# A change to a kernel

A Trainium2 kernel in raw Bass. Each change is traced through the code before it is run; then its result is given, and at the end why.

## The inputs

The reference program's inputs, by name, type and shape:

~~~text
L0_attn_x: float16 [4, 512, 512]
L0_attn_Wq: float16 [512, 512]
L0_attn_Wk: float16 [512, 128]
L0_attn_Wv: float16 [512, 128]
L0_attn_Wo: float16 [512, 512]
L0_ffn_SU_ug: float32 [512]
L0_ffn_SU_dp: float32 [2048]
L0_ffn_Wscale_ug: float32 [4096]
L0_ffn_Wscale_dp: float32 [512]
L0_ffn_W_up: float32 [2048, 512]
L0_ffn_W_gate: float32 [2048, 512]
L0_ffn_W_down: float32 [512, 2048]
L1_attn_Wq: float32 [384, 512]
L1_attn_Wk: float32 [384, 512]
L1_attn_Wv: float32 [384, 512]
L1_attn_Wo: float32 [512, 384]
L1_attn_Wb: float32 [6, 512]
L1_attn_Wa: float32 [6, 512]
L1_attn_Wg: float32 [384, 512]
L1_attn_conv_q: float32 [384, 4]
L1_attn_conv_k: float32 [384, 4]
L1_attn_conv_v: float32 [384, 4]
L1_attn_o_norm_w: float32 [64]
L1_attn_A_log: float32 [6]
L1_attn_dt_bias: float32 [6]
L1_ffn_up_weight: float32 [2048, 512]
L1_ffn_down_weight: float32 [512, 2048]
L1_ffn_up_scale: float32 [2048]
L1_ffn_down_scale: float32 [512]
L1_ffn_output_scale: float32 [1]
~~~

## The kernel

This version passes the check below. Parts that the changes do not touch are left out, as marked.

~~~python
import concourse.bass as bass
from concourse import mybir
from contextlib import ExitStack
F32 = mybir.dt.float32
F16 = mybir.dt.float16
I32 = mybir.dt.int32
ALU = mybir.AluOpType
ACT = mybir.ActivationFunctionType
AX = mybir.AxisListType
P = 128
B, T, D = 4, 512, 512
KT = D // P
TT = T // P
NT = B * TT
NH, NKV = 32, 8
G = NH // NKV
DH = D // NH
# ... lines 18 to 24 left out
NU = B * NKV
STEPS = SC // 2
BSTEPS = NKV * STEPS
LAG = 9
SLOTS = 4
OT = KT + 1
# ... lines 31 to 36 stand in the diff
PREP = -2
DN_AT = (49, 51, 52, 53, 55, 57, 58, 59, 60, 61, 62, 63, 65, 66, 67, 68)
DN_PAIR_AT = (16, 18, 19, 22, 23) + tuple(range(25, 41)) + tuple(range(41, 62, 2))
ABS_AT = tuple(9 + 3 * ft // 4 for ft in range(FT))
# ... lines 41 to 51 stand in the diff
        b, m = t // BSTEPS, t % BSTEPS
        if 0 <= t - PREP - 2 < NCH * KT:
            order.append(("ug", t - PREP - 2))
        if b and m < FFN_STEP and m % 8 == 0:
            order.append(("down", (b - 1) * TT + m // 8))
        if b < B and m >= FFN_STEP:
            order.append(("gu", b, m - FFN_STEP))
    return {k: n for n, k in enumerate(order)}
# ... lines 60 to 74 left out
def misc_order():
    order = [("k", 0), ("q", 0), ("v", 0), ("sum", 0)]
    for t in range(TEND):
        b, m = t // BSTEPS, t % BSTEPS
        if t % STEPS == 0 and 0 < t <= NU * STEPS:
            order.append(("mT", t // STEPS - 1))
        if t in TURN_STEP:
            order.append(("xnT", KT + TURN_STEP.index(t)))
        if t > 0 and t % 4 == (PREP + 1) % 4 and (t - PREP) // 4 < NCH:
            order.append(("sum", (t - PREP) // 4))
        if t in DN_AT:
            order.append(("dn", DN_AT.index(t)))
        if t % 16 == Q_STEP and t // 16 + 1 < NU // 2:
            order.append(("q", t // 16 + 1))
        if m == V_STEP and b + 1 < B:
# ... lines 90 to 97 stand in the diff
    rows = ctx.enter_context(nc.sbuf_tensor("rows", [P, KT * B * T], F16))
    W = {"ug_hi": both[:, 0:KT * 2 * INTER].rearrange("p (k n) -> p k n", k=KT),
         "ug_lo": both[:, KT * 2 * INTER:].rearrange("p (k n) -> p k n", k=KT),
         "xnT": rows[:, :].rearrange("p (k n) -> p k n", k=KT)}
    n1, n2 = 2 * KT * NW1, 2 * KT * NW1 + KT * 2048
    n3 = n2 + HT * D
    W["w1"] = both[:, 0:n1].rearrange("p (i k n) -> p i k n", i=2, k=KT)
    W["up"] = both[:, n1:n2].rearrange("p (k n) -> p k n", k=KT)
    W["down"] = both[:, n2:n3].rearrange("p (k n) -> p k n", k=HT)
# ... lines 107 to 112 stand in the diff
                    ("pw", 2), ("ipw", 2), ("un", 1), ("unh", 1), ("onec", 1), ("expo", 48), ("st", 6 * TT), ("mv", 2 * TT),
                    ("rs0", TT), ("rs", TT)):
        W[name] = left[:, at:at + n]
# ... lines 116 to 122 left out
def layer0(nc, d, x1_dram, W):
    ctx = ExitStack()
    with ctx:
        def sb(name, shape, dt):
# ... lines 127 to 133 stand in the diff
        epscol = sb("epscol", [P, 1], F32)
        had = sb("had", [P, P], F32)
        allone = sb("allone", [P, P], F32)
# ... lines 137 to 140 left out
        wo = sb("wo", [P, KT, D], F16)
# ... lines 142 to 166 left out
        rs = sb("rs", [P, NT], F32)
        nmr = sb("nmr", [P, NT], F32)
# ... lines 169 to 187 left out
        th = sb("th", [P, 2, D], F32)
        xres = sb("xres", [P, 2, D], F16)
        x1 = th
# ... lines 191 to 201 left out
        def x16(b):
            return ug_lo[:, :, CHUNKS[2 * b] * 512:(CHUNKS[2 * b] + 1) * 512]
        def xn(b):
            return ug_lo[:, :, CHUNKS[2 * b + 1] * 512:(CHUNKS[2 * b + 1] + 1) * 512]
        def dn_slot(i):
            return dn[:, i, :] if i < FT else fd[:, 0, :]
        S = {n: sem(n) for n in (
            "x_in0", "x_in1", "x_in2", "x_in3", "const_in", "w_in0", "w_in1", "dn_in0", "dn_in1", "proj_in", "wo_in", "had_in", "scal_in",
            "stats", "mvr", "sd_ready", "rs_ready", "xn_ready",
            "amax_ready", "amax_all", "pow_a", "pow_b", "suc_ready", "bf1", "ug_hi_ready", "sc_ready", "dbf", "dn_abs", "dn_sum", "wmax", "wmax_all", "top_in", "top_a", "dn_hi", "row_hi", "row_lo",
            "init", "slots_set", "heads_in0", "heads_in1", "heads_in2", "heads_in3",
            "sa_ps", "max_done", "sb_ps", "p_ready", "pv_done", "o_free", "rl_ready", "o_done", "oT_ready",
# ... lines 214 to 222 left out
        def _(sp):
            def load_x(b):
                sp.dma_start(x16(b), d["x"][b].rearrange("(t p) n -> p t n", p=P)).then_inc(S[f"x_in{b}"], 16)
# ... lines 226 to 259 left out
            def tail_constants():
                sp.wait_ge(S["gb_full"], GO["gu", B - 1, UG - 1] + 1)
                for i in range(2):
                    sp.wait_ge(S[f"x1_out{i}"], 16 * 2)
                sp.dma_start(nx, x1_dram[0].rearrange("t p n -> p t n")).then_inc(S["x_in0"], 16)
                sp.dma_start(W["wst"][:, 0:2], d["w1"][:, 0:2]).then_inc(S["w_in0"], 16)
                sp.dma_start(W["usn"], d["up_scale"]).then_inc(S["w_in1"], 16)
                sp.dma_start(W["wst"][:, 2:4], d["w1"][:, 2:4]).then_inc(S["w_in1"], 16)
# ... lines 268 to 272 left out
            def load_raw(i):
                if i == 0:
                    sp.wait_ge(S["pv_done"], NU * TT)
# ... lines 276 to 284 left out
            for t in range(TEND):
                b, m = t // BSTEPS - 1, t % BSTEPS
# ... lines 287 to 289 left out
                if t == B * BSTEPS:
                    tail_constants()
                if t - B * BSTEPS in RAW_AT:
                    load_raw(RAW_AT.index(t - B * BSTEPS))
                if t == 29:
                    sp.dma_start(wo[:, :, :], d["wo"]).then_inc(S["wo_in"], 16)
                if (t - PREP - 2) % 4 == 0 and 2 <= (t - PREP - 2) // 4 + 2 < NCH:
# ... lines 297 to 315 stand in the diff
            pool.memset(epscol[:, :], 1e-5).then_inc(S["init"], 1)
            pool.memset(qs[:, :, :], 0.0).then_inc(S["slots_set"], 1)
            pool.memset(mS[:, :, :, :], 0.0).then_inc(S["init"], 1)
            pool.memset(vaug[:, :, :, :, :], 1.0).then_inc(S["init"], 1)
# ... lines 320 to 365 left out
            def residual(n):
                pool.wait_ge(S["mb_took"], MB["wo", n] + 1)
                pool.wait_ge(S[f"xres_in{n % 2}"], 16 * (n // 2 + 1))
                pool.tensor_tensor(x1[:, n % 2, :], fd[:, n % 2, :], xres[:, n % 2, :], ALU.add).then_inc(S["x1_ready"], 1)
# ... lines 370 to 382 left out
            for t in range(TEND):
# ... lines 384 to 402 left out
                if b == B and m == 6:
                    pool.wait_ge(S["t_pads"], 2)
                    pool.wait_ge(S["t_rs0"], 1)
                    pool.tensor_tensor(W["rs"], W["rs0"], W["expo"][:, 0:TT], ALU.pow).then_inc(S["t_rs"], 1)
# ... lines 407 to 410 left out
                fb, fm = (t - 2) // BSTEPS, (t - 2) % BSTEPS
                if fb < B and fm >= FFN_STEP and t % 2 == 0 and (fb or (fm - FFN_STEP) // 2 >= LOW_FIRST):
# ... lines 413 to 420 stand in the diff
                v.wait_ge(S[f"x_in{b}"], 16)
                for tt in range(TT):
                    v.bn_stats(st[:, b * TT + tt, :], x16(b)[:, tt, :]).then_inc(S["stats"], 1)
                for tt in range(b * TT, (b + 1) * TT):
                    v.wait_ge(S["stats"], tt + 1)
                    v.bn_aggr(mv[:, tt, :], st[:, tt, :]).then_inc(S["mvr"], 1)
            def inverse_deviations(b):
                bs = slice(b * TT, (b + 1) * TT)
                v.wait_ge(S["sd_ready"], b + 1)
                v.reciprocal(rs[:, bs], sd[:, bs]).then_inc(S["rs_ready"], 1)
                v.wait_ge(S["rs_ready"], max(1, 2 * b))
                if b:
                    v.scalar_tensor_tensor(nmr[:, bs], mv[:, bs, 0], -1.0, rs[:, bs], ALU.mult, ALU.mult).then_inc(S["rs_ready"], 1)
            def normalise(b):
                inverse_deviations(b)
                for tt in range(TT):
                    n = b * TT + tt
                    v.tensor_scalar(xn(b)[:, tt, :], x16(b)[:, tt, :], mv[:, n, 0:1], rs[:, n:n + 1],
                                    ALU.subtract, ALU.mult).then_inc(S["xn_ready"], 1)
            statistics(0)
# ... lines 441 to 445 left out
            normalise(0)
            statistics(1)
            v.wait_ge(S["w_in0"], 16)
            v.tensor_reduce(amax[:, 1:2], wbuf[0], AX.XY, ALU.max, apply_absolute_value=True).then_inc(S["amax_ready"], 1)
            w0 = wbuf[0].rearrange("p (a s) n -> p a s n", s=2)
            b0 = bfly[0].rearrange("p (a s) n -> p a s n", s=2)
# ... lines 452 to 459 stand in the diff
                                ALU.bitwise_and).then_inc(S["pow_a"], 1)
                v.wait_ge(S["pow_a"], 2 * n + 2)
# ... lines 462 to 482 left out
            def read_bounds(bank):
                v.tensor_reduce(top[:, 0:2], bank[:, 1:1 + NCH].rearrange("p (a s) -> p s a", s=2), AX.X, ALU.max).then_inc(S["top_a"], 1)
                v.tensor_scalar(top[:, 3:4], bank[:, 1 + NCH:2 + NCH], wmxa[:, 1:2], 1e-30, ALU.mult, ALU.max).then_inc(S["top_a"], 1)
# ... lines 486 to 537 left out
            def up_mul(b, ft):
# ... lines 539 to 546 left out
                if b and ft == 0:
                    v.wait_ge(S["x1_out0"], 16 * 2 * b)
# ... lines 549 to 559 left out
            def to_tokens(u):
# ... lines 561 to 563 left out
                v.transpose(oblk[:, :, :].rearrange("p c d -> p (c d)"), OB[:, :]).then_inc(S["o_free"], 1)
            def divide(u):
                g = u % NKV
                v.wait_ge(S["o_free"], u + 1)
# ... lines 568 to 578 left out
            def to_features(u):
                pair = u // 2
                v.wait_ge(S["o_done"], u + 1)
                if pair >= OT:
                    v.wait_ge(S["mb_full"], MB["wo", ((pair - OT) // KT) * TT + TT - 1] + 1)
# ... lines 584 to 598 left out
            def gated(n):
                v.wait_ge(S["g2_done"], n + 1)
                v.wait_ge(S["mb_full"], MB["wo", n] + 1)
                v.scalar_tensor_tensor(fd[:, n % 2, :], MISC[:, :], 0.5, th[:, n % 2, :],
                                       ALU.mult, ALU.mult).then_inc(S["mb_took"], 1)
# ... lines 604 to 624 left out
            def weight_low(kt):
                v.wait_ge(S["t_w1h"], kt + 1)
                v.scalar_tensor_tensor(w1l[:, kt], W["wst"][:, kt], W["ipw"][:, 0:1], w1h[:, kt], ALU.mult, ALU.subtract).then_inc(S["t_w1l"], 1)
# ... lines 628 to 636 left out
            def next_stats():
# ... lines 638 to 640 left out
                v.wait_ge(S["stats"], NT + TT)
                for tt in range(TT):
                    v.bn_aggr(W["mv"][:, tt, :], W["st"][:, tt, :]).then_inc(S["mvr"], 1)
                v.wait_ge(S["mvr"], NT + TT)
                v.tensor_scalar(W["rs0"], W["mv"][:, :, 1], 1e-5, XRAISE ** -2, ALU.add, ALU.mult).then_inc(S["t_rs0"], 1)
            def next_scale():
                v.wait_ge(S["t_rs"], 1)
                for tt in range(TT):
                    v.tensor_scalar(nx[:, tt, :], nx[:, tt, :], W["mv"][:, tt, 0:1], W["rs"][:, tt:tt + 1], ALU.subtract,
                                    ALU.mult).then_inc(S["xn_ready"], 1)
            def next_split():
                v.wait_ge(S["sb_ps"], NU * SC)
                for tt in range(TT):
                    v.wait_ge(S["xn_ready"], NT + tt + 1)
# ... lines 655 to 658 left out
            v.wait_ge(S["init"], 4)
            for t in range(TEND):
                b, m = t // BSTEPS, t % BSTEPS
                p, r = divmod(t - PREP, 4)
                if t - 1 in DN_AT:
                    low_down(DN_AT.index(t - 1))
                if r == 2 and 0 <= p < NCH:
                    take_sum(p)
                if t < NU * STEPS:
                    row_max(2 * t)
                    row_max(2 * t + 1)
                if r == 2 and 0 <= p < NCH:
# ... lines 671 to 680 stand in the diff
                        bound_inputs()
                if t == 29:
# ... lines 683 to 685 left out
                if t % STEPS == 0 and 0 < t <= NU * STEPS:
# ... lines 687 to 689 left out
                if t > FFN_STEP + 1 and (t - 2) // BSTEPS < B and (t - 2) % BSTEPS >= FFN_STEP and t % 2 == 0:
                    up_mul((t - 2) // BSTEPS, ((t - 2) % BSTEPS - FFN_STEP) // 2)
# ... lines 692 to 705 left out
                if b and m in DOWN_END:
                    scale_down((b - 1) * TT + DOWN_END.index(m))
                if b and m - 2 in DOWN_END:
                    second_gate((b - 1) * TT + DOWN_END.index(m - 2))
# ... lines 710 to 712 left out
                if b == B and m == 12:
                    for kt in range(KT):
# ... lines 715 to 722 stand in the diff
            a.activation(topr[:, 0:1], epscol[:, :], ACT.Sqrt)
            a.wait_ge(S["const_in"], 32)
            a.wait_ge(S["slots_set"], 1)
            a.activation(ks[:, :, :], qs[:, :, :], ACT.Identity, bias=onecol[:, :]).then_inc(S["slots_set"], 1)
            def deviations(b):
# ... lines 728 to 738 stand in the diff
                    bk, full, took, k = GB[n % 2], S["gb_full"], S["gb_took"], GO["xnT", n]
                else:
# ... lines 741 to 743 left out
            def column_scale(p):
# ... lines 745 to 748 left out
                a.activation(suc[:, p % 2, :], sun[:, :], ACT.Copy, scale=invp[:, c + 1:c + 2]).then_inc(S["suc_ready"], 1)
            def high_half(n):
# ... lines 751 to 756 left out
                a.activation(ug_hi[:, kt, c * 512:(c + 1) * 512], GB[k % 2][:, :], ACT.Copy,
                             scale=suc[:, p % 2, kt:kt + 1]).then_inc(S["ug_hi_ready"], 1)
            def high_down(j):
# ... lines 760 to 763 left out
                a.activation(dn16(ft, 0), MISC[:, :], ACT.Copy, scale=sudn[:, ft:ft + 1]).then_inc(S["dn_hi"], 1)
# ... lines 765 to 791 left out
            def exps(n):
# ... lines 793 to 795 left out
                a.activation(probs[:, n % (2 * G), :], SB[n % 2][:, :], ACT.Exp,
                             scale=float(DH) ** -0.5).then_inc(S["p_ready"], 1)
            def tanh_gate(b, ft):
# ... lines 799 to 806 left out
                a.activation(tg[:, :], GB[n % 2][:, :], ACT.Tanh, scale=gsc[:, ft:ft + 1]).then_inc(S["tanh_ready"], 1)
            def tanh_down(n):
                a.wait_ge(S["gb_took"], GO["down", n] + 1)
                if n >= 2:
                    a.wait_ge(S[f"x1_out{n % 2}"], 16 * (n // 2))
                if n % TT == 0:
                    a.wait_ge(S["row_lo"], (n // TT + 1) * FT)
                a.activation(th[:, n % 2, :], fd[:, n % 2, :], ACT.Tanh, scale=0.5).then_inc(S["th_ready"], 1)
            def weight_high():
                a.wait_ge(S["pow_a"], POW_END + 4)
                for kt in range(KT):
                    a.activation(w1h[:, kt], W["wst"][:, kt], ACT.Copy, scale=W["ipw"][:, 0:1]).then_inc(S["t_w1h"], 1)
            def raw_sign(i):
                a.wait_ge(S[f"t_raw{i % 3}"], 16 * (i // 3 + 1))
                a.wait_ge(S["t_w1l"], KT)
                dst = W["up"][:, i] if i < KT else W["down"][:, KT * (i - KT):KT * (i - KT) + KT].rearrange("p h n -> p (h n)")
                a.activation(dst, raw[i % 3], ACT.Sign).then_inc(S["t_sign"], 1)
            def next_evict(kt):
                a.wait_ge(S["t_turn"], kt + 1)
                a.activation(W["xT"][:, kt].rearrange("p a b -> p (a b)"), (SA + SB)[kt][:, :].bitcast(F16), ACT.Copy).then_inc(S["t_took"], 1)
            deviations(0)
            for n in range(KT):
                evict_x(n)
# ... lines 830 to 846 stand in the diff
                    exps(2 * (t - LAG))
                    exps(2 * (t - LAG) + 1)
                if t in TURN_STEP:
                    evict_x(KT + TURN_STEP.index(t))
# ... lines 851 to 855 left out
                if t in DN_AT:
                    high_down(DN_AT.index(t))
                if t > FFN_STEP + 1 and (t - 2) // BSTEPS < B and (t - 2) % BSTEPS >= FFN_STEP and t % 2 == 0:
                    high_rows((t - 2) // BSTEPS, ((t - 2) % BSTEPS - FFN_STEP) // 2)
                if t % 16 == Q_STEP + 1 and t // 16 + 1 < NU // 2:
# ... lines 861 to 865 left out
                if b and m - 1 in DOWN_END:
                    tanh_down((b - 1) * TT + DOWN_END.index(m - 1))
                if b == B and m == 9:
                    weight_high()
                if b == B and m == 10:
                    a.wait_ge(S["const_in"], CONST_END)
# ... lines 872 to 881 stand in the diff
                pe.wait_ge(S["xn_ready"], (b + 1) * TT)
                if n < KT:
                    bank, full = GB[n % 2], S["gb_full"]
                    if n >= 2:
                        pe.wait_ge(S["gb_took"], n - 1)
                else:
                    bank, full = MISC, S["mb_full"]
                    pe.wait_ge(S["mb_took"], MB["xnT", n])
                bk = bank[:, :].bitcast(F16)
                for tt in range(TT):
                    mm = pe.transpose(bk[:, tt * P:(tt + 1) * P], xn(b)[:, tt, kt * P:(kt + 1) * P], ident[:, :])
                mm.then_inc(full, 1)
            def sum_maxima(p):
                if p == 0:
                    pe.wait_ge(S["init"], 1)
# ... lines 897 to 901 left out
                pe.matmul(MISC[:, 0:w], allone[:, :], amax[:, 1 + p:1 + p + w], start=True, stop=True).then_inc(S["mb_full"], 1)
# ... lines 903 to 938 left out
            def project_o(n):
                b, tt = divmod(n, TT)
                pe.wait_ge(S["mb_took"], MB["wo", n])
                pe.wait_ge(S["oT_ready"], (b + 1) * KT)
                if n == 0:
                    pe.wait_ge(S["wo_in"], 32)
                for kt in range(KT):
                    mm = pe.matmul(MISC[:, :], oT[:, (b * KT + kt) % OT, tt * P:(tt + 1) * P], wo[:, kt, :],
                                   start=kt == 0, stop=kt == KT - 1)
                mm.then_inc(S["mb_full"], 1)
# ... lines 949 to 982 left out
            def weigh(w):
# ... lines 984 to 986 left out
                if kt == 0 and u:
                    pe.wait_ge(S["o_free"], u)
# ... lines 989 to 1021 left out
            def turn_next():
                pe.wait_ge(S["max_done"], NU * SC)
                pe.wait_ge(S["p_ready"], NU * SC)
                pe.wait_ge(S["t_xl"], TT)
                for kt in range(KT):
                    bk = (SA + SB)[kt][:, :].bitcast(F16)
                    for i, x in enumerate((nxh, nxl)):
# ... lines 1029 to 1034 stand in the diff
            pe.wait_ge(S["gb_took"], KT)
            project_k(0)
            project_q(0)
            project_v(0)
            sum_maxima(0)
            for t in range(TEND):
                b, m = t // BSTEPS, t % BSTEPS
                if t < NU * STEPS + LAG:
                    four_scores(t)
                if t % STEPS == 0 and 0 < t <= NU * STEPS:
# ... lines 1045 to 1059 left out
                if t % 2 and t > LAG and (t - LAG - 2) // 2 < NU * TT:
                    weigh((t - LAG - 2) // 2)
                if t % 16 == Q_STEP and t // 16 + 1 < NU // 2:
                    project_q(t // 16 + 1)
                if m == V_STEP and b + 1 < B:
# ... lines 1065 to 1073 stand in the diff
MT = KW // P
NM = 3 * MT
HH = 3
NW1 = 4 * KW + 2 * LH
CONV = 4
# ... lines 1079 to 1081 left out
ORDER = (3, 4, 5, 0, 1, 2, 6, 7, 8)
# ... lines 1083 to 1090 left out
def bank_order():
    v, a = [], []
    for b in range(B):
# ... lines 1094 to 1098 left out
        for tt in range(TT):
            v += [(b, "KK", tt, 0), (b, "KK", tt, 1), (b, "KQ", tt, 0), (b, "KQ", tt, 1)]
        for tt in range(TT + 1):
# ... lines 1102 to 1116 left out
        v += [(b, "wo", TT - 2)]
    v += [(B - 1, "wo", TT - 1)]
    a += [(B - 1, "yT", TT - 1)]
    return {k: n for n, k in enumerate(v)}, {k: n for n, k in enumerate(a)}
def layer1(nc, d, x1_dram, lt_dram, s_dram, t_dram, out_dram, W):
    VI, AI = bank_order()
    ctx = ExitStack()
    with ctx:
        def sb(name, shape, dt=F32):
# ... lines 1126 to 1135 stand in the diff
        wo1 = sb("wo1", [P, MT, D])
        cw, usn, dsc, onw, ab, negA, un, unh = (W[n] for n in ("cw", "usn", "dsc", "onw", "ab", "negA", "un", "unh"))
        hid = sb("hid", [P, 2, HT, T], F16)
        xT, st, mv, rs0, rs = (W[n] for n in ("xT", "st", "mv", "rs0", "rs"))
        pre = sb("pre", [P, 2, CONV - 1 + T])
# ... lines 1141 to 1169 left out
        res = sb("res", [P, 2, D])
        th = ct
# ... lines 1172 to 1212 left out
        S = {n: sem("l1_" + n) for n in sum(OWN.values(), []) + [
            "wo_in", "pads"]}
# ... lines 1215 to 1231 left out
        def _(sp):
            def load_x(n):
                sp.dma_start(XB[n], x1_dram[n].rearrange("t p n -> p t n")).then_inc(S["xb_in"], 16)
            sp.dma_start(wo1[:, :, :], d["wo1"]).then_inc(S["wo_in"], 16)
            for b in range(B):
                def load_residual(tt):
                    past(sp, f"out{tt % 2}", (b * 2 + tt // 2) * 16)
                    sp.dma_start(res[:, tt % 2, :], x1_dram[b, tt]).then_inc(S[f"res_in{tt % 2}"], 16)
# ... lines 1240 to 1264 left out
                load_inverse(sp, b, 0)
                load_residual(0)
# ... lines 1267 to 1272 stand in the diff
                    if tt < 2:
                        load_residual(tt + 2)
# ... lines 1275 to 1278 left out
        def _(pool):
            pool.memset(pre[:, :, 0:CONV - 1], 0.0).then_inc(S["pads"], 1)
            def rsqrt_var(n):
                pool.wait_ge(S["rs0_r"], n)
                pool.tensor_tensor(rs[:, :], rs0[:, :], expo[:, 0:TT], ALU.pow).then_inc(S["rs_r"], 1)
# ... lines 1284 to 1292 left out
            for b in range(B):
                def spread(tt):
                    if tt > 1:
                        pool.wait_ge(S["a_full"], AI[b, "DT", tt - 2, 1] + 1)
                    pool.wait_ge(S["g_r"], b + 1)
                    pool.tensor_tensor(gU[tt % 2], over(upto, LH), hb(gg[:, tt, :], P), ALU.mult).then_inc(S["gU_r"], 1)
                def square(m):
# ... lines 1300 to 1302 left out
                    pool.tensor_tensor(sqf[m % 2], sil[:, ORDER[m], :], sil[:, ORDER[m], :], ALU.mult).then_inc(S["sq_r"], 1)
# ... lines 1304 to 1360 left out
        def _(v):
# ... lines 1362 to 1383 left out
            for b in range(B):
# ... lines 1385 to 1389 left out
                def conv(m):
                    n = b * NM + m
                    v.wait_ge(S["a_took"], AI[b, "pre", m] + 1)
# ... lines 1393 to 1399 left out
                def silu(m):
                    n = b * NM + m
                    v.wait_ge(S["tanh_c"], n + 1)
                    v.scalar_tensor_tensor(sil[:, ORDER[m], :], ct[:, :], 1.0, cas[m % 3][:, :], ALU.add, ALU.mult).then_inc(S["sil_r"], 1)
                def small(n):
                    v.wait_ge(S["small_r"], b * 5 + n)
                def scale_down(tt):
                    w = b * TT + tt
                    v.wait_ge(S["down_full"], w + 1)
                    v.tensor_tensor(gate2(tt), split(fbank[tt % 2][:, :]), split(dsc[:, :]), ALU.mult).then_inc(S["fd_r"], 1)
# ... lines 1410 to 1413 left out
                def gated(n, tt):
                    k = VI[n, "wo", tt]
                    v.wait_ge(S["v_full"], k + 1)
                    v.wait_ge(S["g2_r"], n * TT + tt + 1)
                    v.scalar_tensor_tensor(gate2(tt), split(vbank[k % 3][:, :]), 0.5, gate2(tt), ALU.mult, ALU.mult).then_inc(S["v_took"], 1)
                def residual(n, tt):
                    v.wait_ge(S["v_took"], VI[n, "wo", tt] + 1)
                    v.wait_ge(S[f"res_in{tt % 2}"], (n * 2 + tt // 2 + 1) * 16)
                    v.tensor_tensor(split(res[:, tt % 2, :]), gate2(tt), split(res[:, tt % 2, :]), ALU.add).then_inc(S["out_r"], 1)
# ... lines 1423 to 1533 left out
                for tt in range(TT + 1):
# ... lines 1535 to 1550 left out
                    if rec:
                        v.wait_ge(S["kv_full"], 2 * w + 1)
                        v.tensor_tensor(heads(Kt), heads(fbank[0][:, 0:KW]), hb(vec[:, rt, LH:2 * LH], HD), ALU.mult).then_inc(S["kv_took"], 1)
                        v.wait_ge(S["kv_full"], 2 * w + 2)
                        v.tensor_tensor(heads(Rv), heads(fbank[1][:, 0:KW]), hb(rvs[:, rt, :], HD), ALU.mult).then_inc(S["kv_took"], 1)
# ... lines 1556 to 1565 left out
                    if rec:
# ... lines 1567 to 1579 left out
                        v.scalar_tensor_tensor(gt, gt, 1.0, take("gate", rt)[:, 0:KW], ALU.add, ALU.mult).then_inc(S["v_took"], 1)
# ... lines 1581 to 1588 left out
                    if rec:
                        v.tensor_tensor(o1, take("O", rt)[:, 0:KW], o1, ALU.add).then_inc(S["v_took"], 1)
# ... lines 1591 to 1600 left out
                    if inv:
                        v.tensor_copy(RT[0:HD, :, HD:P], heads(take("Z", tt)[:, 0:KW])[0:HD]).then_inc(S["v_took"], 1)
# ... lines 1603 to 1608 left out
        def _(a):
            def turn_x(n, kts):
                for kt in kts:
                    a.wait_ge(S["a_full"], AI[n, "xT", kt] + 1)
                    a.activation(xT[:, kt, :, :].rearrange("p a b -> p (a b)"), abank[AI[n, "xT", kt] % 3][:, :].bitcast(F16), ACT.Copy).then_inc(S["a_took"], 1)
            a.wait_ge(S["pads"], 1)
            for b in range(B):
                def take(*key):
                    a.wait_ge(S["a_full"], AI[(b, *key)] + 1)
                    return abank[AI[(b, *key)] % 3]
                def hidden(ht):
# ... lines 1620 to 1626 left out
                    a.activation(r32s(ht), fbank[ht % 2][:, :], ACT.Relu, scale=usn[:, ht:ht + 1]).then_inc(S["r32_r"], 1)
                    a.activation(hid[:, 0, ht, :], fbank[ht % 2][:, :], ACT.Relu, scale=usn[:, ht:ht + 1]).then_inc(S["r32_r"], 1)
                def down_tanh(tt):
# ... lines 1630 to 1633 left out
                    a.activation(split(th[:, :]), gate2(tt), ACT.Tanh, scale=0.5).then_inc(S["th_r"], 1)
                def evict_y(n, rt):
                    k = AI[n, "yT", rt]
                    a.wait_ge(S["a_full"], k + 1)
                    a.activation(yT[:, :, rt * P:(rt + 1) * P], abank[k % 3][:, 0:KW].rearrange("p (m c) -> p m c", m=MT), ACT.Copy).then_inc(S["a_took"], 1)
                a.activation(ba, take("ba")[0:2 * LH, :], ACT.Copy, scale=un[0:2 * LH, :]).then_inc(S["a_took"], 1)
                def evict_pre(m):
                    n = b * NM + m
                    past(a, "conv", (n - 1) * (CONV - 1) if m >= 2 else b * NM * (CONV - 1))
                    a.activation(pre[:, m % 2, CONV - 1:], take("pre", m)[:, :], ACT.Copy, scale=un[:, :]).then_inc(S["a_took"], 1)
                    a.wait_ge(S["a_took"], AI[b, "pre", m] + 1)
                    past(a, "sil_r", n - 2 if m >= 3 else b * NM)
                    if m == 2:
                        past(a, "out0", b * 32)
                    a.activation(cas[m % 3][:, :], pre[:, m % 2, 0:T], ACT.Copy, scale=cw[:, ORDER[m], 0:1]).then_inc(S["tap"], 1)
                def tanh_conv(m):
                    n = b * NM + m
                    a.wait_ge(S["conv"], (n + 1) * (CONV - 1))
                    past(a, "sil_r", n)
                    a.activation(ct[:, :], cas[m % 3][:, :], ACT.Tanh, scale=0.5).then_inc(S["tanh_c"], 1)
# ... lines 1654 to 1670 left out
                a.activation(tb, z[:, :, 0:LH], ACT.Tanh, scale=0.5).then_inc(S["tb_r"], 1)
# ... lines 1672 to 1674 left out
                a.activation(lz, ez, ACT.Ln, bias=onec[:, :]).then_inc(S["lz_r"], 1)
# ... lines 1676 to 1715 left out
                for tt in range(TT + 1):
# ... lines 1717 to 1719 left out
                    if rec:
# ... lines 1721 to 1724 left out
                        a.activation(gt, vbank[VI[b, "gate", rt] % 3][:, 0:KW], ACT.Tanh, scale=unh[:, :]).then_inc(S["gate_t"], 1)
                    if rec:
                        a.activation(U, take("U", rt)[:, 0:KW], ACT.Copy).then_inc(S["a_took"], 1)
# ... lines 1728 to 1755 left out
        def _(pe):
            def turn_x(n, kts):
                for kt in kts:
# ... lines 1759 to 1764 left out
                    mm.then_inc(S["a_full"], 1)
            for b in range(B):
# ... lines 1767 to 1770 left out
                def afill(*key):
                    n = AI[(b, *key)]
                    past(pe, "a_took", n - 2)
                    return abank[n % 3]
                def three(bk, lhs, rhs):
                    n = 0
                    for kt in range(KT):
                        for i, j in ((0, 0), (0, 1), (1, 0)):
                            mm = pe.matmul(bk, lhs(i, kt), rhs(j, kt), start=n == 0, stop=n == 3 * KT - 1)
                            n += 1
                    return mm
                def x_half(i, kt):
# ... lines 1783 to 1809 left out
                def turn_y(n, rt):
# ... lines 1811 to 1813 left out
                    for m in range(MT):
                        mm = pe.transpose(abank[k % 3][:, m * P:(m + 1) * P], outs[rt % 2][:, m * P:(m + 1) * P], ident)
                    mm.then_inc(S["a_full"], 1)
                def project_out(n, tt):
                    k = VI[n, "wo", tt]
# ... lines 1819 to 1822 left out
                    for m in range(MT):
                        mm = pe.matmul(vbank[k % 3][:, :], yT[:, m, tt * P:(tt + 1) * P], wo1[:, m, :], start=m == 0, stop=m == MT - 1)
                    mm.then_inc(S["v_full"], 1)
# ... lines 1826 to 1836 stand in the diff
                    mm = pe.matmul(bk[:, tt * 2 * LH:(tt + 1) * 2 * LH], ba[:, tt * P:(tt + 1) * P], ident[0:2 * LH, 0:2 * LH],
                                   start=True, stop=True)
# ... lines 1839 to 1841 left out
                def squares(m):
                    pe.wait_ge(S["sq_r"], b * 2 * MT + m + 1)
                    bk = vbank[VI[b, "ss"] % 3]
                    for tt in range(TT):
                        c = tt * 2 * LH + 2 * ORDER[m]
# ... lines 1847 to 1863 left out
                mm.then_inc(S["a_full"], 1)
                def head(base, hh, tt):
                    return sil[64 * (hh % 2):64 * (hh % 2) + 64, base + hh // 2, tt * P:(tt + 1) * P]
                def pairs(nm, tt, base):
                    banks = [vfill(nm, tt, hf) for hf in range(2)]
# ... lines 1869 to 1878 left out
                def differences(tt):
                    for hf in range(2):
                        bk = afill("DT", tt, hf)
                        pe.wait_ge(S["gU_r"], b * TT + tt + 1)
                        pe.matmul(bk[:, 0:HH * P], after, gU[tt % 2][:, hf:LH:2, :], start=True, stop=True).then_inc(S["a_full"], 1)
# ... lines 1884 to 1897 left out
                pe.sem_inc(S["v_full"], 1)
# ... lines 1899 to 1905 left out
                pe.transpose(bk[0:TT * LH, 0:P], sn.rearrange("p t h -> p (t h)"), ident).then_inc(S["a_full"], 1)
# ... lines 1907 to 1918 left out
                for tt in range(TT + 1):
# ... lines 1920 to 1945 left out
                    def products_Y5():
# ... lines 1947 to 1951 left out
                        mm.then_inc(S["a_full"], 1)
# ... lines 1953 to 1956 left out
                        mm.then_inc(S["a_full"], 1)
                    if inv:
                        product_X5()
                    if rec:
# ... lines 1961 to 1964 left out
                        banks = [vfill("S", rt, hf) for hf in range(2)]
# ... lines 1966 to 1972 left out
                    if rec:
                        rk = slice(rt * P, (rt + 1) * P)
                        bk = vfill("gate", rt)
                        three(bk[:, 0:KW], lambda i, kt: xT[:, kt, i, rk], lambda j, kt: w1[:, j, kt, 3 * KW:4 * KW]).then_inc(S["v_full"], 1)
                    if rec:
# ... lines 1978 to 1981 left out
                        mm.then_inc(S["a_full"], 1)
# ... lines 1983 to 2019 left out
def host_layout(i):
# ... lines 2021 to 2032 left out
    wo = a["L0_attn_Wo"].reshape(KT, 2, G, DH, D).transpose(0, 2, 1, 3, 4)
# ... lines 2034 to 2041 left out
    w1 = np.concatenate([a[n] for n in ("L1_attn_Wq", "L1_attn_Wk", "L1_attn_Wv", "L1_attn_Wg", "L1_attn_Wb", "L1_attn_Wa")], 0)
# ... lines 2043 to 2070 left out
def kernel(**inputs):
# ... lines 2072 to 2079 left out
    x1 = nc.dram_tensor("x1_scratch", (B, TT, P, D), F32, kind="Internal").ap()
# ... lines 2081 to 2083 left out
    with ExitStack() as kept:
        W = shared_buffers(nc, kept)
# ... lines 2086 to 2089 left out
~~~

## The check

Each version is built for the chip and then run in the instruction-level simulator with its race detector on. The run must end, and the outputs must be finite and agree with the reference within bounds. A version can fail by a data race, a semaphore race, a deadlock, NaN or inf, wrong values, a read of memory that it has not written, or a refusal by the build. The simulator fills memory that was never written with NaN and refuses most reads of bytes that still belong to an earlier tile.

## Change 1, to the kernel above

~~~diff
--- before.py
+++ after.py
@@ -31,6 +31,9 @@
 FFN_STEP = 32
 DOWN_END = (8, 16, 24, 32)
 OUT_STEP = (17, 19, 28, 35)
+OUT_LAST = (17, 21, 28, 35)
+NEXT_STEP, EVICT_STEP = 19, 20
+XRES_STEP = (17, 19, 24, 25)
 Q_STEP, V_STEP, K_STEP = 5, 43, 49
 TEND = B * BSTEPS + OUT_STEP[-1] + 4
 CHUNKS = (0, 4, 1, 5, 2, 6, 3, 7)
@@ -41,11 +44,14 @@
 RAW_AT = (11, 12, 13, 21, 23, 24, 25, 26)
 SIGN_AT = (18, 19, 20, 21, 22, 23, 26, 27)
 LOW_FIRST = 3
+WARM = 22
 POOL_UNITS = range(5, NU - 2)
 ROW_TOP = 2.0 ** 14
 DOWN_TOP = 2.0 ** 18
 TURN_STEP = (1, 2, 9, 10, 11, 13, 14, 17, 18, 19, 25, 26)
 DN_ORDER = (0, 2, 3, 4, 5, 6, 7, 1)
+def out_step(b):
+    return OUT_LAST if b == B else OUT_STEP
 def gb_order():
     order = [("xnT", n) for n in range(KT)]
     for t in range(TEND):
@@ -90,8 +96,8 @@
             order.append(("v", b + 1))
         if m == K_STEP and b + 1 < B:
             order.append(("k", b + 1))
-        if b and m in OUT_STEP:
-            order.append(("wo", (b - 1) * TT + OUT_STEP.index(m)))
+        if b and m in out_step(b):
+            order.append(("wo", (b - 1) * TT + out_step(b).index(m)))
     return {k: n for n, k in enumerate(order)}
 def shared_buffers(nc, ctx):
     both = ctx.enter_context(nc.sbuf_tensor("both", [P, 2 * KT * 2 * INTER], F16))
@@ -107,6 +113,9 @@
     W["wst"] = both[:, n1:2 * n1].bitcast(F32).rearrange("p (k n) -> p k n", k=KT)
     W["xT"] = rows[:, 0:KT * 2 * T].rearrange("p (k i t) -> p k i t", k=KT, i=2)
     W["xb"] = rows[:, KT * 2 * T:].bitcast(F32)
+    W["x1_last"] = ctx.enter_context(nc.semaphore("x1_last"))
+    W["vpair"] = ctx.enter_context(nc.psum_tensor("vpair", [P, 2, 512], F32))
+    W["banks"] = [W["vpair"][:, 0], W["vpair"][:, 1]] + [ctx.enter_context(nc.psum_tensor(f"bank{i}", [P, 512], F32))[:, :] for i in range(2, 8)]
     left, at = both[:, n3:].bitcast(F32), 0
     for name, n in (("cmat", 4 * P), ("dsc", D), ("onw", KW), ("blocks", HD), ("ident16", P // 2), ("cw", NM * CONV),
                     ("usn", HT), ("ab", 2 * LH), ("negA", LH), ("hsel", 2), ("rowm", 1), ("osc", 1), ("am", 3), ("ama", 2),
@@ -127,7 +136,7 @@
             return ctx.enter_context(nc.sbuf_tensor(name, shape, dt))
         def sem(name):
             return ctx.enter_context(nc.semaphore(name))
-        bank = [ctx.enter_context(nc.psum_tensor(f"bank{i}", [P, 512], F32)) for i in range(8)]
+        bank = W["banks"]
         SA, SB, OB, GB, MISC = bank[0:2], bank[2:4], bank[4], bank[5:7], bank[7]
         ident = sb("ident", [P, P], F16)
         onecol = sb("onecol", [P, 1], F32)
@@ -297,19 +306,19 @@
                     load_chunk((t - PREP - 2) // 4 + 2)
                 if t % STEPS == STEPS - 2 and 1 < t // STEPS + 2 < NU:
                     load_heads(t // STEPS + 2)
-                if b >= 0 and m in OUT_STEP:
-                    tt = OUT_STEP.index(m)
+                if b >= 0 and m in XRES_STEP:
+                    tt = XRES_STEP.index(m)
                     n = b * TT + tt
                     if n >= 2:
                         sp.wait_ge(S["x1_ready"], n - 1)
                     sp.dma_start(xres[:, tt % 2, :], d["x"][b, tt * P:(tt + 1) * P, :]).then_inc(S[f"xres_in{tt % 2}"], 16)
-                if b >= 0 and m - 3 in OUT_STEP:
-                    tt = OUT_STEP.index(m - 3)
+                if b >= 0 and m - 3 in out_step(b + 1):
+                    tt = out_step(b + 1).index(m - 3)
                     n = b * TT + tt
                     sp.wait_ge(S["x1_ready"], n + 1)
-                    sp.dma_start(x1_dram[b, tt], x1[:, tt % 2, :]).then_inc(S[f"x1_out{tt % 2}"], 16)
-            sp.wait_ge(S["x1_out0"], 16 * NT // 2)
-            sp.wait_ge(S["x1_out1"], 16 * NT // 2)
+                    sp.dma_start(x1_dram[b, tt], x1[:, tt % 2, :]).then_inc(S[f"x1_out{tt % 2}"] if n < NT - 2 else W["x1_last"], 16)
+            sp.wait_ge(S["x1_out0"], 16 * (NT // 2 - 1))
+            sp.wait_ge(S["x1_out1"], 16 * (NT // 2 - 1))
         @block.gpsimd
         def _(pool):
             pool.memset(allone[:, :], 1.0).then_inc(S["init"], 1)
@@ -413,8 +422,8 @@
                     low_rows(fb, (fm - FFN_STEP) // 2)
                 if t % STEPS == 3 and t // STEPS - 2 in POOL_UNITS:
                     divide(t // STEPS - 2)
-                if b and m - 2 in OUT_STEP:
-                    residual((b - 1) * TT + OUT_STEP.index(m - 2))
+                if b and m - 2 in out_step(b):
+                    residual((b - 1) * TT + out_step(b).index(m - 2))
         @block.vector
         def _(v):
             def statistics(b):
@@ -452,8 +461,6 @@
             v.tensor_tensor(b0[:, :, 0, :], w0[:, :, 0, :], w0[:, :, 1, :], ALU.add).then_inc(S["bf1"], 1)
             v.tensor_tensor(b0[:, :, 1, :], w0[:, :, 0, :], w0[:, :, 1, :], ALU.subtract).then_inc(S["bf1"], 1)
             inverse_deviations(1)
-            statistics(2)
-            inverse_deviations(2)
             def power_of_two(c, n):
                 v.wait_ge(S["pow_a"], 2 * n + 1)
                 v.tensor_scalar(powr[:, c:c + 1].bitcast(I32), amaxa[:, c:c + 1].bitcast(I32), 0x7F800000, None,
@@ -671,10 +678,10 @@
                     chunk_scales(p)
                 if 0 <= t - PREP - 3 < NCH * KT:
                     low_half(t - PREP - 3)
-                if t == 1:
-                    statistics(3)
-                if t == 2:
-                    inverse_deviations(3)
+                if t in (1, 3):
+                    statistics(2 + t // 2)
+                if t in (2, 4):
+                    inverse_deviations(1 + t // 2)
                 if r == 0 and 0 <= p < NCH:
                     chunk_max(p)
                     if p == NCH - 1:
@@ -715,8 +722,8 @@
                         weight_low(kt)
                 if b == B and m == 13:
                     column_scales()
-                if b and m - 1 in OUT_STEP:
-                    gated((b - 1) * TT + OUT_STEP.index(m - 1))
+                if b and m - 1 in out_step(b):
+                    gated((b - 1) * TT + out_step(b).index(m - 1))
         @block.scalar
         def _(a):
             a.wait_ge(S["init"], 2)
@@ -728,11 +735,12 @@
                 bs = slice(b * TT, (b + 1) * TT)
                 a.wait_ge(S["mvr"], (b + 1) * TT)
                 a.activation(sd[:, bs], mv[:, bs, 1], ACT.Sqrt, bias=epscol[:, :]).then_inc(S["sd_ready"], 1)
-            def normalise(b):
-                a.wait_ge(S["rs_ready"], 2 * b + 1)
-                for n in range(b * TT, (b + 1) * TT):
-                    a.activation(xn(b)[:, n % TT, :], x16(b)[:, n % TT, :], ACT.Identity, bias=nmr[:, n:n + 1],
-                                 scale=rs[:, n:n + 1]).then_inc(S["xn_ready"], 1)
+            def normalise(b, tt):
+                n = b * TT + tt
+                if tt == 0:
+                    a.wait_ge(S["rs_ready"], 2 * b + 1)
+                a.activation(xn(b)[:, tt, :], x16(b)[:, tt, :], ACT.Identity, bias=nmr[:, n:n + 1],
+                             scale=rs[:, n:n + 1]).then_inc(S["xn_ready"], 1)
             def evict_x(n):
                 b, kt = divmod(n, KT)
                 if n < KT:
@@ -830,17 +838,16 @@
             deviations(1)
             evict_k(0)
             evict_q(0)
-            deviations(2)
             a.wait_ge(S["init"], 4)
             evict_v(0)
-            normalise(1)
-            normalise(2)
+            for tt in range(TT):
+                normalise(1, tt)
             for t in range(TEND):
                 b, m = t // BSTEPS, t % BSTEPS
-                if t == 2:
-                    deviations(3)
-                if t == 3:
-                    normalise(3)
+                if t in (2, 4):
+                    deviations(2 + (t == 4))
+                if 3 <= t < 3 + 2 * TT:
+                    normalise(2 + (t - 3) // TT, (t - 3) % TT)
                 if b < B and m > FFN_STEP and m % 2:
                     tanh_gate(b, (m - FFN_STEP) // 2)
                 if 0 <= t - LAG < NU * STEPS:
@@ -872,10 +879,14 @@
                     a.activation(W["negA"], W["negA"], ACT.Exp).then_inc(S["t_negA"], 1)
                 if t - B * BSTEPS in SIGN_AT:
                     raw_sign(SIGN_AT.index(t - B * BSTEPS))
-            for kt in range(KT):
-                next_evict(kt)
+                if t - B * BSTEPS == EVICT_STEP:
+                    for kt in range(KT):
+                        next_evict(kt)
         @block.tensor
         def _(pe):
+            pe.wait_ge(S["init"], 1)
+            for n in range(WARM):
+                pe.matmul(OB[:, 0:P], allone[:, :], allone[:, :], start=True, stop=True)
             pe.wait_ge(S["const_in"], 32)
             def turn_x(n):
                 b, kt = divmod(n, KT)
@@ -1029,6 +1040,19 @@
                         for tt in range(TT):
                             mm = pe.transpose(bk[:, i * T + tt * P:i * T + (tt + 1) * P], x[:, tt, kt * P:(kt + 1) * P], ident[:, :])
                     mm.then_inc(S["t_turn"], 1)
+            def project_next():
+                pe.wait_ge(S["t_w1l"], KT)
+                pe.wait_ge(S["t_took"], KT)
+                pe.wait_ge(S["o_free"], NU)
+                for i, w in enumerate((slice(4 * KW, NW1), slice(ORDER[0] * P, ORDER[0] * P + P))):
+                    n = 0
+                    for kt in range(KT):
+                        for x, y in ((0, 0), (0, 1), (1, 0)):
+                            mm = pe.matmul(bank[3 + i][0:w.stop - w.start, :], W["w1"][:, x, kt, w], W["xT"][:, kt, y, :],
+                                           start=n == 0, stop=n == 3 * KT - 1)
+                            n += 1
+                    mm.then_inc(S["t_turn"], 1)
+                pe.wait_ge(S["t_turn"], KT + 2)
             for n in range(KT):
                 turn_x(n)
             pe.wait_ge(S["proj_in"], 48)
@@ -1065,9 +1089,11 @@
                     project_v(b + 1)
                 if m == K_STEP and b + 1 < B:
                     project_k(b + 1)
-                if b and m in OUT_STEP:
-                    project_o((b - 1) * TT + OUT_STEP.index(m))
-            turn_next()
+                if b == B and m == NEXT_STEP:
+                    turn_next()
+                if b and m in out_step(b):
+                    project_o((b - 1) * TT + out_step(b).index(m))
+            project_next()
 HD = 64
 LH = 6
 KW = LH * HD
@@ -1126,10 +1152,7 @@
             return ctx.enter_context(nc.sbuf_tensor(name, shape, dt))
         def sem(name):
             return ctx.enter_context(nc.semaphore(name))
-        vpair = ctx.enter_context(nc.psum_tensor("vpair", [P, 2, 512], F32))
-        vbank = [vpair[:, 0], vpair[:, 1], ctx.enter_context(nc.psum_tensor("vbank2", [P, 512], F32))]
-        abank = [ctx.enter_context(nc.psum_tensor(f"abank{i}", [P, 512], F32)) for i in range(3)]
-        fbank = [ctx.enter_context(nc.psum_tensor(f"fbank{i}", [P, 512], F32)) for i in range(2)]
+        vpair, vbank, abank, fbank = W["vpair"], W["banks"][0:3], W["banks"][3:6], W["banks"][6:8]
         ident16, cmat, rowm, blocks, hsel, onec, expo = (W[n] for n in ("ident16", "cmat", "rowm", "blocks", "hsel", "onec", "expo"))
         ident, upto, after, ones = (cmat[:, i, :] for i in range(4))
         w1, up, down = W["w1"], W["up"], W["down"]
@@ -1267,6 +1290,8 @@
                 load_residual(1)
                 if b + 1 < B:
                     sp.wait_ge(S["down_full"], (b + 1) * TT)
+                    if b + 2 == B:
+                        sp.wait_ge(W["x1_last"], 32)
                     load_x(b + 1)
                 for tt in range(TT - 1):
                     store_out(b, tt)
@@ -1826,11 +1851,18 @@
                 bk = afill("ba")
                 if b:
                     pe.wait_ge(S["a_took"], AI[b, "xT", KT - 1] + 1)
-                three(bk[0:2 * LH, :], lambda i, kt: w1[:, i, kt, 4 * KW:NW1], x_half).then_inc(S["a_full"], 1)
+                if b:
+                    three(bk[0:2 * LH, :], lambda i, kt: w1[:, i, kt, 4 * KW:NW1], x_half).then_inc(S["a_full"], 1)
+                else:
+                    pe.sem_inc(S["a_full"], 1)
                 def pre_tile(m):
                     bk = afill("pre", m)
                     three(bk[:, :], lambda i, kt: w1[:, i, kt, ORDER[m] * P:(ORDER[m] + 1) * P], x_half).then_inc(S["a_full"], 1)
-                pre_tile(0)
+                if b:
+                    pre_tile(0)
+                else:
+                    afill("pre", 0)
+                    pe.sem_inc(S["a_full"], 1)
                 bk = vfill("bat")
                 pe.wait_ge(S["a_took"], AI[b, "ba"] + 1)
                 for tt in range(TT):
~~~

### Trace

1. Hunks in order.
- Constants: `OUT_LAST`, `NEXT_STEP`, `EVICT_STEP`, `XRES_STEP`, `WARM`, `out_step(b)`. `misc_order` uses `out_step`.
- `shared_buffers` now owns semaphore `x1_last`, PSUM `vpair` and six further banks. `bank` in layer 0 becomes a list of views.
- SP: `xres` load steps move. The stores n = 14, 15 increment `x1_last`, and the closing waits shrink.
- Pool and DVE: `residual` and `gated` follow `out_step`. Statistics 2 and 3 move to t = 1..4.
- ACT: `deviations` and `normalise` are spread over t = 2..10, and `next_evict` moves to m = 20.
- PE: 22 warm-up matmuls into `OB`, `turn_next` at m = 19, new `project_next` into banks 3 and 4.
- Layer 1: banks come from `W`, a new `x1_last` wait stands before `load_x(3)`, and two b = 0 products are replaced by `sem_inc`.

2. PSUM space and type. `vpair` takes two banks and `bank2..bank7` six, so 8 of 8. Both layers now use the same kept tensors and layer 1 allocates none. The uses `SB[n % 2][:, :]` and `.bitcast(F16)` work on a view as on a tensor; the old `vbank[0]` was already such a view. This closes.

3. Warm-up. `pe.wait_ge(S["init"], 1)` precedes it, and Pool's first memset, of `allone`, makes that increment. Each matmul writes 128 fp32 columns with `start=True`. Later PE writes of `OB` follow in order, and the Trainium skill states that matmuls complete in program order. No other engine touches `OB` before `weigh` has filled it. Closed.

4. Statistics. With b = 2 at t = 1, `mvr` reaches 12. ACT's `deviations(2)` heads t = 2 and raises `sd_ready` to 3. DVE's `inverse_deviations(2)` runs later in t = 2: `rs_ready` was 3 after b = 0, 1, the reciprocal makes 4, which is the wait `2 * b`, and the product makes 5. ACT at t = 3 waits for `2 * 2 + 1` = 5. For b = 3 the values are `mvr` 16, `sd_ready` 4, `rs_ready` 6 then 7, and the ACT wait at t = 7 is 7. Each wait is met by something issued no later. No cycle.

5. Is `xn` ready for the turns? `TURN_STEP` index 4 is t = 11, n = 8, needing `xn_ready` 12; ACT makes the twelfth at t = 6. n = 12 is at t = 18 and needs 16, made at t = 10. Chunk overwrites by `low_half` are in left-out lines. If the chunks go in `CHUNKS` order, `x16(2)` is overwritten from t = 17, well after t = 6.

6. Output steps, taking BSTEPS = 64. For the last batch, PE runs `wo` at 17, 21, 28, 35; DVE at 18, 22, 29, 36; Pool at 19, 23, 30, 37; SP stores at 20, 24, 31, 38. SP's `b` is one less, so `out_step(b + 1)` picks the same tuple. TEND leaves m up to 38, so the last store is issued. `xres` at m = 24, tt = 2 waits `x1_ready` ≥ n - 1, which is `residual` of tt = 0; at m = 25 it waits for tt = 1, from Pool m = 23. Slot reuse and the parity semaphores hold.

7. Early `turn_next`. It writes banks 0..3 after `max_done` and `p_ready` reach `NU * SC`; the last `exps` is at m = 8. It needs `t_xl`, made by DVE in left-out lines whose step is not printed. ACT evicts at m = 20 into `rows[:, 0:4096]`. The `gu` products that read `xnT` were issued on PE before m = 0 of the tail, and the `t_turn` increments come from later matmuls, so those reads are past.

8. `project_next`. It waits `t_w1l` KT (behind which stands `t_w1h`), `t_took` KT, so bank 3 is evicted, and `o_free` NU, so `OB` is read out. Shapes: `w` of 2 * LH = 12 columns gives 12 output partitions by 512; the other slice gives 128 by 512. Operand pairs (0,0), (0,1), (1,0) are those of `three`. The final wait `KT + 2` makes both complete. Layer 1 expects `abank[0]` = bank 3 and `abank[1]` = bank 4; that "ba" and "pre" 0 are AI 0 and 1 for b = 0 fits the issue order, though those lines of `bank_order` are left out. The two `sem_inc`s have no earlier `a_full` matmul in flight. Nothing wrong here.

9. Store counts. Even n = 0..12 gives seven, `16 * (NT // 2 - 1)` = 112 on `x1_out0`, likewise on `x1_out1`. `tanh_down(15)` waits 16 * 7. These agree. In DRAM, `load_x(3)` at b = 2 follows `wait_ge(W["x1_last"], 32)`, and batch 3 residuals come later on SP. The DRAM side is closed.

10. What of the SBUF source of those two stores? They read `x1[:, tt % 2, :]`, and `x1 = th`, an `sb(...)` tensor of layer 0's own `ctx`. That context ends with layer 0, and layer 1 opens a new one and allocates `wo1`, `hid` (2 * HT * 512 halves), `pre`, `res` and more over the freed bytes. Formerly the waits at `16 * NT // 2` held SP until every store had landed. Now SP passes at 112 with n = 14 and 15 possibly in flight; n = 15 is issued immediately before. The Trainium skill gives a DMA about 2 µs fixed cost, and names the completion semaphore as what orders it.

11. Can another wait close step 10? `x1_last` is a new name, so no unchanged line can wait on it. Its only wait is on SP at b = 2. `project_next` waits on `t_turn`, and an engine barrier between the blocks does not cover these two stores, which SP has not waited for. Layer 1 begins at once with `sp.dma_start(wo1...)`, the `pre` pads memset and the evictions, and writes `hid`, `sil`, `cas` and `res` in b = 0. For safety all 4 KiB of `th` would have to lie where layer 1 makes no early write that is unordered against the two stores. The offset of `th` depends on left-out allocations, so this cannot be shown either way, but layer 1 rewrites nearly all its buffers in every batch.

12. Weighing. Counts, banks and products trace clean. The exposed place is `th`, read by the stores of n = 14, 15 with no ordering against layer 1's first write of the same bytes. The forecast is a data race on SBUF; a pass remains possible if those bytes fall outside layer 1's early writes.

Verdict before the run: it fails with a data race (chance of passing: 45 in 100).

### Result

The version failed with a data race.

~~~text
RaceCondition: Single-core race (core 0)
WRITE(res) without proper synchronization with prior op READ(th) that updates x1_last to 32, but this WRITE only waited on x1_last >= 0. The prior op is SDMA packets on HWDGE queue of SP (qSPDynamicHW) engines 0,1,2,3,4,5,6,7,8,9,10,11,12,13,14,15 (#336 on engine 0).
Prior Instruction I-536 :  SP DMACopy wait:S[x1_ready]>=16 out=[dt.float32@x1_scratch_set+983040:[[512, 128], [1, 512]]] in=[dt.float32@th_set+512:[[1024, 128], [1, 512]]] queue=qSPDynamicHW mode=Copy oob_is_err=True cce_op=AluOpType.bypass single_packet=False ant_dge_precooked=True  update:S[x1_last]+=16
Current Instruction I-13402 : ACT Activation wait:S[l1_a_took]>=4 out=[dt.float32@res_set:[[1024, 128], [1, 512]]] in=[dt.float32@pre_set:[[1030, 128], [1, 512]], 0, dt.float32@both_set+15940:[[16384, 128], [1, 1]], 0] func=ActivationFunctionType.Copy  update:S[l1_tap]++1
~~~

## Trying a fix

Step 10 found it: `x1_ready>=16`, `th_set+512` and `x1_scratch_set+983040` are store n = 15, read from slot 1. ACT's `cas[2]` write, `l1_tap`, lands in `res`. Unseen layouts could expose other writers, including `load_residual`, so layer 0's SP must await `x1_last` 32.

~~~diff
--- before.py
+++ after.py
@@ -320,4 +320,5 @@
             sp.wait_ge(S["x1_out0"], 16 * (NT // 2 - 1))
             sp.wait_ge(S["x1_out1"], 16 * (NT // 2 - 1))
+            sp.wait_ge(W["x1_last"], 32)
         @block.gpsimd
         def _(pool):
~~~

Both last stores add 16 to `x1_last`, so 32 proves that both reads of `th` are over before SP leaves the block and layer 1 reuses any byte. This is the ordering that the closing waits gave before. The stores depend on nothing in layer 1, so no cycle arises, and `project_next` can still run beside them. The later wait before `load_x(3)` stays valid. A second fault hidden behind this race is the remaining risk. Chance of passing: 88 in 100.

The patched version passed the check.

The run confirms that `x1_last` 32 at the end of layer 0's block clears the race; the patched version was not run on a chip. "must await" is too strong: a wait before ACT's `cas` write at `m == 2`, b = 0, would order the reported pair. Other writers over `th` were a guess at left-out lines. All of layer 1 now waits, so the last two stores lose their overlap with it, and the wait on `x1_last` before `load_x(3)` no longer holds anything back. That SP's wait holds ACT as well rests on the barrier between the two blocks, whose code is not printed; the pass bears it out.

## Why change 1 failed

The rule comes from the Trainium skill's page on DMA: a DMA's full completion increment means that all its data has landed, and with that its source has been read; no partial count does.

Before the change, `sp.wait_ge(S["x1_out1"], 16 * NT // 2)`, 128, and its `x1_out0` twin kept SP in the block until all stores had landed.

A chip has no other ordering here, so rows of the last tile could be stored corrupted. How often timing would expose it is not known from these runs.

The trace in hindsight. The forecast before the first run was right. Step 10 decided it, and step 11 closed the escape: no layer 1 wait on `x1_last` before b = 2. Step 12 left the later write open as layer 1's "first write of the same bytes"; the message supplied the buffer and the engine.

Steps 9, 10 and 11 hold where they decide the case. Step 3's claim about `OB`, step 5's chunk order, step 7's `t_xl` and step 8's bank order rest partly on left-out lines. Step 11's remark on buffers rewritten every batch is a guess. The result settles the open doubt over the address of `th` for slot 1, the source of store n = 15; the message says nothing of slot 0. The patched version passed with the rest of the change in place, so no second fault showed in the check, though no hunk was tested alone.

To carry over. When a kernel's closing wait for a DMA out of a scoped SBUF buffer is shortened or moved to another semaphore, find the writes by any engine or DMA to those bytes after the scope ends. Check that each is ordered after the DMA, for instance after its full increment, by its own wait or through another engine that waited; guarding only the DRAM destination leaves the SBUF source open.
